# A change to a kernel

A Trainium2 kernel in raw Bass. Each change is traced through the code before it is run; then its result is given, and at the end why.

## The inputs

From the reference program:

~~~python
kernel_name = 'mk_vit_tower_d2_tok_img1024_r4_2649e9'
~~~

The reference program's inputs, by name, type and shape:

~~~text
x: float32 [16, 3, 96, 96]
L0_tok_W: float32 [256, 768]
L0_tok_b: float32 [256]
L0_tok_cls_token: float32 [1, 1, 256]
L0_tok_pos_embed: float32 [1, 37, 256]
L0_attn_w_kv_down: float32 [256, 128]
L0_attn_w_kv_up: float32 [128, 2048]
L0_attn_w_q: float32 [256, 1024]
L0_attn_w_out: float32 [1024, 256]
L0_ffn_gate_w: float32 [8, 256]
L0_ffn_w_gate: float32 [8, 1024, 256]
L0_ffn_w_up: float32 [8, 1024, 256]
L0_ffn_w_down: float32 [8, 256, 1024]
L1_attn_ln1_g: float32 [256]
L1_attn_ln1_b: float32 [256]
L1_attn_Wq: float32 [256, 1024]
L1_attn_Wk: float32 [256, 1024]
L1_attn_Wv: float32 [256, 1024]
L1_attn_Wo: float32 [1024, 256]
L1_attn_ln2_g: float32 [256]
L1_attn_ln2_b: float32 [256]
L1_attn_Wf1: float32 [256, 1024]
L1_attn_Wf2: float32 [1024, 256]
L1_ffn_norm_scale: float32 [256]
L1_ffn_w_router: float32 [8, 256]
L1_ffn_w_up: float32 [8, 1024, 256]
L1_ffn_w_down: float32 [8, 256, 512]
~~~

## The kernel

This version passes the check below. Parts that the changes do not touch are left out, as marked.

~~~python
from contextlib import ExitStack
import concourse.bass as bass
from concourse import mybir
ALU = mybir.AluOpType
ACT = mybir.ActivationFunctionType
AXX = mybir.AxisListType.X
F32 = mybir.dt.float32
F32R = mybir.dt.float32r
BF16 = mybir.dt.bfloat16
U32 = mybir.dt.uint32
P = 128
IMAGES, D, SEQ = 16, 256, 37
TOK = IMAGES * SEQ
KD = D // P
NG, TG = IMAGES // 2, 2 * SEQ
GROUPS = [(TG * g, TG) for g in range(NG)]
TILES = [(t, min(P, TOK - t)) for t in range(0, TOK, P)]
NT = len(TILES)
EARLY = 2 * P
MEETS = [(t0 // TG, (t0 + size - 1) // TG) for t0, size in TILES]
PARTS = [sum(b - a + 1 for a, b in MEETS[:i]) for i in range(NT + 1)]
HALF = TOK // 2
PD = 768
KP = PD // P
HEADS, DH = 16, 64
HD = HEADS * DH
KH = HD // P
RANK = 128
HU = 8
UNITS = NG * HEADS // HU
LAG = 3
NPM = LAG + 1
EXPERTS = 8
GE = NG * EXPERTS
PICKS = SEQ // EXPERTS * 2
# ... lines 36 to 39 left out
DF = 1024
KF = DF // P
BLOCKS = (2 * TOK + EXPERTS * (P - 1)) // P
LEVELS = -(-TOK // P)
EPS_LN, EPS_RMS, EPS_DEN = 1e-5, 1e-6, 1e-6
SCALE = DH ** -0.5
MASKED = -1e30
W0 = 2 * KD * I0 + K0 * D
W1 = KD * 2 * I1 + K1 * D
BANK = 512
CONST = {}
# ... lines 51 to 57 left out
NCONST = _at
GAIN1, BIAS1, GAIN2, BIAS2, NSCALE = range(5)
VALUE_PIECES = [sum(PARTS[f + 1] - PARTS[f] for f in range(i % 2, i + 1, 2)) for i in range(NT)]
def tiles_of(g):
    return [i for i in range(NT) if MEETS[i][0] <= g <= MEETS[i][1]]
def batches(tiles):
    return [range(i, min(i + 2, len(tiles))) for i in range(0, len(tiles), 2)]
def column_pieces(t0, n):
    out = []
    if t0 < BANK:
        w = min(n, BANK - t0)
        out.append((lambda m: m, lambda m: t0, 0, w))
    if t0 + n > BANK:
        a = max(t0, BANK)
        out.append((lambda m: 2, lambda m: a - BANK + m * (TOK - BANK), a - t0, t0 + n - a))
    return out
def vit_tower(nc, patches_a, patches_b, tok_w, places, add_a, add_b, w_q, w_kvd, w_kvu, w_out, gate_w, w_e0,
              l1_wq, l1_wk, l1_wv, l1_wo, l1_wf1, l1_wf2, params, router, w_e1, consts, out):
    with ExitStack() as ctx:
        base = (nc.sbuf_base + 31) // 32 * 32
        end = nc.sbuf_usable_end
        def put(name, shape, offset, dt=F32):
            size = 4
            for n in shape[1:]:
                size *= n
            return nc.alloc_sbuf_tensor_at(name, shape, dt, offset=offset), offset + (size + 31) // 32 * 32
        def sem(name):
            return ctx.enter_context(nc.semaphore(name))
# ... lines 86 to 98 left out
            s_, at = put(f"stat{n}", [P, 8, 12], at)
            stat.append(s_)
        att_small, at = put("att_small", [P, 2, NPM, 3, HU], at)
        rsm, at = put("rsm", [P, 4, 8 * 8], at)
        idx_u, at = put("idx_u", [P, NT, 8], at, U32)
        picks, at = put("picks", [P, 6, NT * 8], at)
        g_rows, at = put("g_rows", [P, 4, NT * 8], at)
        rows_at = at
        h, r_ = put("h", [P, NT, D], at)
        x, r_ = put("x", [P, NT, D], r_)
        h2, r_ = put("h2", [P, NT, D], rows_at)
        z, r_ = put("z", [P, NT, D], r_)
        xa_hi, _ = put("xa_hi", [P, KD, TOK], r_, F32R)
        nrm, at = put("nrm", [P, NT, D], r_)
        xt_a, at = put("xt_a", [P, KD, TOK], at)
        xt_b, at = put("xt_b", [P, KD, TOK], at)
        xb_hi, _ = put("xb_hi", [P, KD, TOK], at - 2 * ((KD * TOK * 4 + 31) // 32 * 32), F32R)
        xa_lo, _ = put("xa_lo", [P, KD, TOK], at - 2 * ((KD * TOK * 4 + 31) // 32 * 32), F32R)
        lat_hi, lat_at = put("lat_hi", [P, 1, TOK], at - (KD * TOK * 4 + 31) // 32 * 32, F32R)
        lat_lo, _ = put("lat_lo", [P, 1, TOK], lat_at, F32R)
        xb_lo, _ = put("xb_lo", [P, KD, TOK], at - (KD * TOK * 4 + 31) // 32 * 32, F32R)
        rank, at = put("rank", [P, 6, NT * EXPERTS], at)
        pos, at = put("pos", [P, 2, NT], at, U32)
        bounds, at = put("bounds", [P, 2, EXPERTS], at, mybir.dt.int32)
        B = at
        qt, at = put("qt", [P, KH, TOK], at)
        kt, at = put("kt", [P, KH, TOK], at)
        v, at = put("v", [P, NG, HD], at)
        pm, at = put("pm", [P, NPM, HU * TG], at)
        pt, at = put("pt", [P, 2, HU * TG], at)
        B_end = at
        b = B
        d_idx, b = put("d_idx", [P, P * PICKS], b, F32R)
        xe, _ = put("xe", [P, D], b)
        onehot, b = put("onehot", [P, PARTS[NT], P], b)
        d_pick, b = put("d_pick", [P, 2, P], b)
        aff, b = put("aff", [P, 96], b)
        xin, b = put("xin", [P, KD, EXPERTS * P], b)
        spread, b = put("spread", [P, EXPERTS, TOK], b, F32R)
        hid0, b = put("hid0", [P, 3, K0, P], b)
        sg0, b = put("sg0", [P, 2, BANK], b)
        xe_hi, b = put("xe_hi", [P, D], b, F32R)
        xe_lo, b = put("xe_lo", [P, D], b, F32R)
        slot2_at = b
        assert b + W0 * 4 <= B_end, (b + W0 * 4, B_end)
        b = B
        xblk, b = put("xblk", [P, D], B + 32 * 1024)
# ... lines 146 to 160 left out
        zeros, _ = put("zeros", [P, BLOCKS + 2, D], B + KH * TOK * 2 * 4)
# ... lines 162 to 164 left out
        C = at
# ... lines 166 to 169 left out
        wq0_lo, _ = put("wq0_lo", [P, KD, HD], C, F32R)
# ... lines 171 to 180 left out
        E = at
        v_rows, _ = put("v_rows", [P, 2, HD], E)
# ... lines 183 to 220 left out
        addp, _ = put("addp", [SEQ, 2, D], B)
        ps = ctx.enter_context(nc.psum_tensor("ps", [P, 8, BANK], F32))
        def const(name, rows=P):
            a, z_ = CONST[name]
            return cst[0:rows, a:z_]
# ... lines 226 to 235 left out
            def __init__(self, name, two=False):
                self.made, self.added = sem(name + "_made"), sem(name + "_added")
                self.var, self.rstd = sem(name + "_var"), sem(name + "_rstd")
                if two:
                    self.var2, self.rstd2 = sem(name + "_var2"), sem(name + "_rstd2")
                self.normed, self.turned, self.xt = sem(name + "_normed"), sem(name + "_turned"), sem(name + "_xt")
        r_tok, r_out0, r_mid, r_out1, r_ffn = [Rows(n, n in ("mid", "ffn"))
                                               for n in ("tok", "out0", "mid", "out1", "ffn")]
# ... lines 244 to 259 left out
        affinity_set, affinity_made, d_ready, picks_made, onehot_set = (
            sem("affinity_set"), sem("affinity_made"), sem("d_ready"), sem("picks_made"), sem("onehot_set"))
# ... lines 262 to 265 left out
        h2t_set, h2_set = sem("h2t_set"), sem("h2_set")
        ffn_made, ffn_act = sem("hidden_made"), sem("hidden_act")
        zeros_set, d_zeroed = sem("zeros_set"), sem("d_zeroed")
        logits1, diff1, exped1, chosen_set, ranked, bounds_set = (
            sem("logits1"), sem("diff1"), sem("exped1"), sem("chosen_set"), sem("ranked"), sem("bounds_set"))
        d_sorted = [sem("d_sorted_low"), sem("d_sorted_high")]
        d_xblk, x_turned, xbt_set = sem("d_xblk"), sem("x_turned"), sem("xbt_set")
        gu1, silu1, hid1_set, down1, y_set, d_y, pos_set, out_set = (
            sem("gu1"), sem("silu1"), sem("hid1_set"), sem("down1"), sem("y_set"), sem("d_y"), sem("pos_set"),
            sem("out_set"))
        w0_high, w0_split, w0_split_up, x0_high, lat_high = (
            sem("w0_high"), sem("w0_split"), sem("w0_split_up"), sem("x0_high"), sem("lat_high"))
        wf_split, ft_split = sem("wf_split"), sem("ft_split")
        w_high, w_split, x_split = sem("w_high"), sem("w_split"), sem("x_split")
        stored = sem("stored")
        d_low, d_high = sem("d_low"), [sem(f"d_high_{i}") for i in range(NT)]
        xs = nc.dram_tensor("xs", ((BLOCKS + 2) * P, D), F32, kind="Internal").ap()
        block = ctx.enter_context(nc.Block())
        @block.sync
        def _(sp):
            def store_blocks(e, e_last):
                first = sp.value_load(bounds[0:1, 0, e:e + 1], min_val=0, max_val=BLOCKS)
                last = sp.value_load(bounds[0:1, 1, e_last:e_last + 1], min_val=1, max_val=BLOCKS)
                with sp.Fori(first, last) as b:
                    sp.wait_ge(y_set, b + 2)
                    sp.dma_start(xs[bass.ds(b * P, P), :], yblk[:]).then_inc(d_y, 16)
                return last
            def place_values(a):
                for i, (t0, size) in enumerate(TILES):
                    sp.wait_ge(a.v, 2 * i + 2)
                    for g in range(MEETS[i][0], MEETS[i][1] + 1):
                        first, last = max(t0, g * TG), min(t0 + size, (g + 1) * TG)
                        sp.dma_start(v[first - g * TG:last - g * TG, g, :], v_rows[first - t0:last - t0, i % 2, :])\
                            .then_inc(a.d_v[i % 2], 16)
                for i in range(NT - 2, NT):
                    sp.wait_ge(a.d_v[i % 2], 16 * VALUE_PIECES[i])
# ... lines 302 to 321 left out
            sp.dma_start(slot0[0][:], w_e0[0]).then_inc(d_e0[0], 16)
            sp.wait_ge(r_out0.made, NT)
            sp.dma_start(slot0[2][:], w_e0[2]).then_inc(d_e0[2], 16)
            for e in range(3, EXPERTS):
# ... lines 326 to 339 left out
            for n in range(4):
                store_blocks(n, n)
                sp.dma_start(slot1[n][:], w_e1[n + 4]).then_inc(d_e1[n], 16)
            for e, e_last in ((4, EXPERTS - 2), (EXPERTS - 1, EXPERTS - 1)):
                blocks_end = store_blocks(e, e_last)
                sp.wait_ge(d_y, 16 * blocks_end + 16)
                sp.sem_inc(stored, 1)
            for i in range(NT - 1):
                sp.wait_ge(out_set, i + 1)
                sp.dma_start(out[i * P:(i + 1) * P, :], orow[:, i, :]).then_inc(d_final, 16)
            sp.wait_ge(d_final, 16 * NT)
        MID_BANKS = [0, 1, 2, 3, 6]
        def half(c):
            return slice(c * HALF, (c + 1) * HALF)
        def chunks(w):
            width = w.shape[2]
            return [(k, slice(c, min(c + BANK, width))) for k in range(w.shape[1]) for c in range(0, width, BANK)]
        def in_parts(w, x, blocks, cols, tokens, x_first=False):
            pairs = [(wp[:, k, cols], xp[:, k, tokens]) for k in range(blocks)
                     for wp, xp in ((w[0], x[0]), (w[0], x[1]), (w[1], x[0]))]
            return [(b, a) for a, b in pairs] if x_first else pairs
        def turned_tile(i, size):
            return ps[:, 4 + i % 2, 0:KD * P].rearrange("p (k n) -> p k n", k=KD)[:, :, 0:size]
        WF_CHUNKS = sum(len(chunks(w)) for w, _, _ in parts_f)
        wf_chunks = [(part, k, cols) for part in parts_f for k, cols in chunks(part[0])]
# ... lines 365 to 380 left out
        def values0(i, n):
            return in_parts(parts0[2][1:], (lat_hi, lat_lo), 1, slice(HD + n * BANK, HD + (n + 1) * BANK),
                            slice(TILES[i][0], sum(TILES[i])), x_first=True)
        def values1(i, n):
            return in_parts(parts1[2][1:], (xb_hi, xb_lo), KD, slice(n * BANK, (n + 1) * BANK),
                            slice(TILES[i][0], sum(TILES[i])), x_first=True)
        def place(n):
            return n % 2 * 4 + n // 2
        def job_result(j, dst):
            return ps[0:dst.shape[0], j % 8, 0:dst.shape[1]]
        @block.tensor
        def _(pe):
            def rows(r, tiles, product, src, step_lag=4, first=0, scores=None, ring=range(4)):
                n = len(tiles)
                for s in range(n + step_lag):
# ... lines 396 to 399 left out
                    if s >= step_lag:
                        i = s - step_lag
                        pe.wait_ge(r.normed, i + 1)
                        if i >= 2:
                            pe.wait_ge(r.xt, i - 1)
                        turn(src[0:tiles[i][1], i, :], tiles[i][1], 4 + i % 2).then_inc(r.turned, 1)
                        if scores is not None and i >= 1:
                            pe.wait_ge(r.xt, i)
# ... lines 408 to 411 left out
            def router_scores(xt, weights, spans, made):
                def scores(i):
                    for n, (t0, size) in enumerate(spans):
                        if sum(TILES[i]) - TILES[i][1] < t0 + size <= sum(TILES[i]):
                            for k in range(KD):
                                last = nc.tensor.matmul(ps[0:size, 6, n * EXPERTS:(n + 1) * EXPERTS],
                                                        xt[:, k, t0:t0 + size], weights[:, k, :],
                                                        start=(k == 0), stop=(k == KD - 1))
                            last.then_inc(made, 1)
                return scores
            def turn(src, size, bank):
                for k in range(KD):
                    last = nc.tensor.transpose(ps[:, bank, k * P:k * P + size], src[:, k * P:(k + 1) * P],
                                               ident[0:size, 0:size])
                return last
            def projections(a, jobs, deps):
                for j, (operands, _) in enumerate(jobs):
                    if j in deps:
                        for s, n in deps[j]:
                            pe.wait_ge(s, n)
                    if j >= 8:
                        pe.wait_ge((a.by_act, a.by_dve)[j % 2], (j - 8) // 2 + 1)
                    n = len(operands)
                    for k, (lhs, rhs) in enumerate(operands):
                        last = nc.tensor.matmul(job_bank(j, lhs, rhs), lhs, rhs, start=(k == 0), stop=(k == n - 1))
                    last.then_inc(a.made, 1)
            def job_bank(j, lhs, rhs):
                return ps[0:lhs.shape[1], j % 8, 0:rhs.shape[1]]
            def attention(a, values, out_rows, tiles, product):
                for s in range(UNITS + LAG + 1):
                    if s < 2 * NT:
                        if s >= 1:
                            pe.wait_ge(a.v, s)
                        operands = values(s // 2, s % 2)
                        for k, (lhs, rhs) in enumerate(operands):
                            last = nc.tensor.matmul(ps[0:TILES[s // 2][1], 7, :], lhs, rhs, start=(k == 0),
                                                    stop=(k == len(operands) - 1))
                        last.then_inc(a.v_made, 1)
                    if s < UNITS:
                        if s >= 2:
                            pe.wait_ge(a.masked, s - 1)
                        gs, hs = s * HU // HEADS, s * HU % HEADS
                        for n in range(HU):
                            m, r = (hs + n) // 2, (hs + n) % 2 * DH
                            cols = slice(gs * TG, (gs + 1) * TG)
                            last = nc.tensor.matmul(
                                ps[0:TG, 2 * (s % 2) + n % 2, n // 2 * TG:(n // 2 + 1) * TG],
                                qt[r:r + DH, m, cols], kt[r:r + DH, m, cols], start=True, stop=True)
                        last.then_inc(a.scored, 1)
                    u = s - LAG - 1
                    g, h0 = u * HU // HEADS, u * HU % HEADS
                    if u >= 0:
                        pe.wait_ge(a.pt, u + 1)
                        for i in tiles_of(g):
                            pe.wait_ge(a.d_v[i % 2], 16 * VALUE_PIECES[i])
                        if u >= 1:
                            pe.wait_ge(a.y, u)
                        for n in range(HU):
                            r = n % 2 * DH
                            last = nc.tensor.matmul(
                                ps[r:r + DH, 6, n // 2 * TG:(n // 2 + 1) * TG],
                                v[0:TG, g, (h0 + n) * DH:(h0 + n + 1) * DH],
                                pt[0:TG, u % 2, place(n) * TG:(place(n) + 1) * TG], start=True, stop=True)
                        last.then_inc(a.y_made, 1)
                    u = s - LAG
                    if 0 <= u < UNITS:
                        pe.wait_ge(a.p, u + 1)
                        if u >= 1:
                            pe.wait_ge(a.pt, u)
                        for n in range(HU):
                            last = nc.tensor.transpose(
                                ps[0:TG, 4 + n // 4, (n % 4) * TG:(n % 4 + 1) * TG],
                                pm[0:TG, u % NPM, n * TG:(n + 1) * TG], ident[0:TG, 0:TG])
                        last.then_inc(a.pt_made, 1)
                    i = s - UNITS
                    if i >= 0:
                        pe.wait_ge(a.masked, UNITS - 1 + i // 2 if i < 2 else UNITS)
                        pe.wait_ge(a.y, units_before(sum(tiles[i])))
                        product(i, ps[0:tiles[i][1], i, 0:D]).then_inc(out_rows.made, 1)
            def units_before(token):
                return -(-token // TG) * (HEADS // HU)
            def product_of(lhs, rhs, blocks, tiles):
                def product(s, dst):
                    t0, size = tiles[s]
                    for k in range(blocks):
                        last = nc.tensor.matmul(dst, lhs[:, k, t0:t0 + size], rhs[:, k, :],
                                                start=(k == 0), stop=(k == blocks - 1))
                    return last
                return product
            pe.wait_ge(d_tok, 16)
            def patch_rows(i, dst):
                t0, size = TILES[i]
                if t0 in (0, EARLY):
                    pe.wait_ge(d_pat[t0 // EARLY], 16)
                if i == NT - 1:
                    pe.wait_ge(d_const, 16)
                src, t = (pat_a, t0) if t0 < EARLY else (pat_b, t0 - EARLY)
                for k in range(KP):
                    nc.tensor.matmul(dst, src[:, k, t:t + size], wtok[:, k, :], start=(k == 0), stop=False)
                if i == 0:
                    pe.wait_ge(addp_set, 1)
                return nc.tensor.matmul(dst, place_of[:, t0:t0 + size], addp[:, 0, :], start=False, stop=True)
# ... lines 514 to 525 left out
            def residual(tiles):
                for i in tiles:
                    t0, size = TILES[i]
                    for m in range(KD):
                        for bank, col, off, w in column_pieces(t0, size):
                            bk = bank(m)
                            nc.tensor.matmul(ps[:, bk, col(m):col(m) + w], h[0:size, i, m * P:(m + 1) * P],
                                             ident[0:size, off:off + w], start=fresh[bk], stop=False,
                                             skip_group_check=True)
                            fresh[bk] = False
            residual(range(0, 2))
            pe.wait_ge(affinity_set, 1)
            nc.tensor.transpose(ps[0:GE, 7, 0:TG], rsm[0:TG, 2, :], ident[0:TG, 0:TG]).then_inc(affinity_made, 1)
            residual(range(2, 4))
            pe.wait_ge(d_ready, 1)
            for n in range(2):
                nc.tensor.matmul(ps[:, 4 + n, :], ones_r[0:GE, :], d_idx[0:GE, n * BANK:(n + 1) * BANK],
                                 start=True, stop=True)
            for n in range(2):
                last = nc.tensor.matmul(ps[:, 6, n * EXPERTS:(n + 1) * EXPERTS], d_pick[0:GE, n, :],
                                        const("same_expert", GE), start=True, stop=True)
            last.then_inc(picks_made, 1)
            residual(range(4, NT))
            pe.wait_ge(onehot_set, 1)
            for g in range(NG):
                bank = 4 + g % 4
                if g >= 4:
                    pe.wait_ge((xin_act, xin_dve)[g % 2], (g - 4) // 2 + 1)
                tiles = tiles_of(g)
                for k in range(KD):
                    for i in tiles:
                        size = TILES[i][1]
                        last = nc.tensor.matmul(ps[:, bank, k * P:(k + 1) * P], x[0:size, i, k * P:(k + 1) * P],
                                                onehot[0:size, PARTS[i] + g - MEETS[i][0], :],
                                                start=(i == tiles[0]), stop=(i == tiles[-1]))
                last.then_inc(gathered, 1)
            pe.wait_ge(xin_act, NG // 2)
            pe.wait_ge(xin_dve, NG // 2)
            def gate_up0(n, e, half, i=None):
                if e is None or e >= 1:
                    pe.wait_ge(hid0_set, 2 * (e if e is not None else i) + half - 1)
                for w in range(2):
                    for m in range(4):
                        for k in range(KD):
                            a = (w * KD + k) * I0 + (half * 4 + m) * P
                            rhs = (xin[:, k, e * P:(e + 1) * P] if e is not None
                                   else xin[:, k, bass.ds(i * P, P)])
                            last = nc.tensor.matmul(ps[:, 4 + 2 * half + w, m * P:(m + 1) * P],
                                                    slot0[n][:, a:a + P], rhs, start=(k == 0), stop=(k == KD - 1))
                last.then_inc(gu0, 1)
            def down_product0(n, done):
                pe.wait_ge(hid0_set, 2 * done)
                for k in range(K0):
                    a = 2 * KD * I0 + k * D
                    last = nc.tensor.matmul(ps[:, 3, 0:D], hid0[:, n, k, :], slot0[n][:, a:a + D],
                                            start=(k == 0), stop=(k == K0 - 1))
                last.then_inc(down0, 1)
            def combine0(e, done):
                pe.wait_ge(xe_set, done)
                for m in range(KD):
                    for bank, col, off, w in column_pieces(0, TOK):
                        rhs = spread[:].rearrange("p e t -> p (e t)")[:, bass.ds(e * TOK + off, w)]
                        for part in (xe_hi, xe_lo):
                            last = nc.tensor.matmul(ps[:, bank(m), col(m):col(m) + w], part[:, m * P:(m + 1) * P],
                                                    rhs, start=False, stop=False, skip_group_check=True)
                last.then_inc(comb0, 1)
# ... lines 592 to 595 left out
            with pe.Fori(0, 2) as i:
                for n in (1, 2, 0):
                    e = 3 * i + (n if n else 3)
                    pe.wait_ge(d_e0[n], 16 * i + (16 if n else 32))
                    gate_up0(n, None, 0, e)
                    down_product0((n + 2) % 3, e)
# ... lines 602 to 610 left out
            def h2_rows(s, dst):
                if s == 0:
                    pe.wait_ge(h2t_set, 3)
                t0, size = TILES[s]
                for k in range(KD):
                    last = nc.tensor.transpose(dst[:, k * P:(k + 1) * P], xt_a[:, k, t0:t0 + size], ident)
                return last
# ... lines 618 to 629 left out
            pe.wait_ge(r_out1.xt, NT)
            pe.wait_ge(wf_split, WF_CHUNKS)
            for j in range(2 * KF):
                c, m = j // KF, j % KF
                if j % KF == 0:
                    pe.wait_ge(x_split, NT + (NT if c else 3))
                if j >= 8:
                    pe.wait_ge(ffn_act, j - 7)
# ... lines 638 to 642 left out
            def ffn_rows(i, dst):
                t0, size = TILES[i]
                pe.wait_ge(ffn_act, 2 * KF if i == NT - 1 else KF + 1 + i)
                pe.wait_ge(ft_split, KF if t0 + size <= HALF else 2 * KF)
                pairs = [(fp[:, k, t0:t0 + size], wp[:, 0, k * D:(k + 1) * D]) for k in range(KF)
                         for fp, wp in ((ft_hi, wf2_hi), (ft_lo, wf2_hi), (ft_hi, wf2_lo))]
                for k, (lhs, rhs) in enumerate(pairs):
                    last = nc.tensor.matmul(dst, lhs, rhs, start=(k == 0), stop=(k == len(pairs) - 1))
                return last
            rows(r_ffn, TILES, ffn_rows, xn1, scores=router_scores(xt_b, rw, TILES, logits1))
            pe.wait_ge(chosen_set, 1)
            for f in range(NT):
                nc.tensor.matmul(ps[:, 4, (f + 1) * EXPERTS:(NT + 1) * EXPERTS].rearrange("p (i e) -> p i e", e=EXPERTS),
                                 ones_bf[:], chosen[:, f * EXPERTS:(f + 1) * EXPERTS].unsqueeze(1)
                                 .broadcast_to([P, NT - f, EXPERTS]), start=(f == 0), stop=False,
                                 skip_group_check=True)
            nc.tensor.matmul(ps[:, 4, 0:NT * EXPERTS], before_bf[:], chosen[:], start=False, stop=True,
                             skip_group_check=True).then_inc(ranked, 1)
            def turn_block(landed):
                pe.wait_ge(d_xblk, landed)
                turn(xblk, P, 2).then_inc(x_turned, 1)
            pe.wait_ge(bounds_set, 1)
            turn_block(16)
            ends = [pe.value_load(bounds[0:1, 1, e:e + 1], min_val=1, max_val=BLOCKS) for e in range(EXPERTS)]
            for e in range(EXPERTS):
                n = e % 4
                pe.wait_ge(d_e1[n], 16 * (e // 4) + 16)
                with pe.Fori(0 if e == 0 else ends[e - 1], ends[e]) as b:
                    pe.wait_ge(xbt_set, b + 1)
                    for half_ in range(2):
                        for w in range(2):
                            for m in range(2):
                                for k in range(KD):
                                    a = k * 2 * I1 + w * I1 + (2 * half_ + m) * P
                                    last = nc.tensor.matmul(ps[:, 4 + 2 * half_ + w, m * P:(m + 1) * P],
                                                            slot1[n][:, a:a + P], xbt[:, k, :],
# ... lines 679 to 690 left out
        def _(act):
            def turned(r, tiles, dst, gain=None, bias=None):
                for i, (t0, size) in enumerate(tiles):
                    act.wait_ge(r.turned, i + 1)
                    src = ps[:, 4 + i % 2, 0:KD * P].rearrange("p (k n) -> p k n", k=KD)[:, :, 0:size]
                    if gain is None:
                        last = nc.scalar.activation(dst[:, :, t0:t0 + size], src, ACT.Copy)
                    for k in range(KD if gain is not None else 0):
                        if bias is None:
                            last = nc.scalar.activation(dst[:, k, t0:t0 + size], src[:, k, :], ACT.Copy,
                                                        scale=par[:, k, gain:gain + 1])
                        else:
                            last = nc.scalar.activation(dst[:, k, t0:t0 + size], src[:, k, :], ACT.Identity,
                                                        scale=par[:, k, gain:gain + 1],
                                                        bias=par[:, k, bias:bias + 1])
                    last.then_inc(r.xt, 1)
            def attention(a, softmax):
                for s in range(UNITS + LAG + 1):
                    if s < 2 * NT:
                        i, n = s // 2, s % 2
                        act.wait_ge(a.v_made, s + 1)
                        if i >= 2 and n == 0:
                            act.wait_ge(a.d_v[i % 2], 16 * VALUE_PIECES[i - 2])
                        nc.scalar.activation(v_rows[0:TILES[i][1], i % 2, n * BANK:(n + 1) * BANK],
                                             ps[0:TILES[i][1], 7, :], ACT.Copy).then_inc(a.v, 1)
                    if s < UNITS:
                        if not softmax and s % 2 == 1:
                            if s == 1:
                                act.wait_ge(d_ffn, 32)
                            (w, hi, _), k, cols = wf_chunks[s // 2]
                            nc.scalar.activation(hi[:, k, cols], w[:, k, cols], ACT.Copy).then_inc(w_high, 1)
                    u = s - LAG - 1
                    if u >= 0:
                        g, m0 = u * HU // HEADS, u * HU % HEADS // 2
                        act.wait_ge(a.y_made, u + 1)
                        nc.scalar.activation(
                            qt[:, m0:m0 + HU // 2, g * TG:(g + 1) * TG],
                            ps[:, 6, 0:4 * TG].rearrange("p (m n) -> p m n", m=4), ACT.Copy).then_inc(a.y, 1)
                    if softmax and 1 <= s <= UNITS:
                        w = s - 1
                        act.wait_ge(a.shifted, w + 1)
                        nc.scalar.activation(pm[0:TG, w % NPM, :], pm[0:TG, w % NPM, :], ACT.Exp).then_inc(a.expd, 1)
                    u = s - LAG
                    if 0 <= u < UNITS:
                        act.wait_ge(a.pt_made, u + 1)
                        if u >= 2:
                            act.wait_ge(a.y_made, u - 1)
                        nc.scalar.activation(
                            pt[0:TG, u % 2, :].rearrange("p (b n) -> p b n", b=2),
                            ps[0:TG, 4:6, 0:4 * TG], ACT.Copy).then_inc(a.pt, 1)
            def high_parts(part, done):
                w, hi, _ = part
                for k, cols in chunks(w):
                    nc.scalar.activation(hi[:, k, cols], w[:, k, cols], ACT.Copy).then_inc(done, 1)
            act.wait_ge(d_qkv, 48)
            for part in parts0:
                high_parts(part, w0_high)
            for i, (t0, size) in enumerate(TILES):
                act.wait_ge(r_tok.turned, i + 1)
                nc.scalar.activation(xa_hi[:, :, t0:t0 + size], turned_tile(i, size), ACT.Copy).then_inc(x0_high, 1)
            for j in range(2):
                act.wait_ge(a0.made, j + 1)
                dst = jobs0[j][1]
                nc.scalar.activation(dst, job_result(j, dst), ACT.Copy).then_inc(lat_high, 1)
            act.wait_ge(a0.by_act, 1)
            for j in range(2, len(jobs0), 2):
                act.wait_ge(a0.made, j + 1)
                dst = jobs0[j][1]
                nc.scalar.activation(dst, job_result(j, dst), ACT.Copy).then_inc(a0.by_act, 1)
            attention(a0, True)
            turned(r_out0, TILES, xt_a)
            act.wait_ge(shifted0, 1)
            nc.scalar.activation(rsm[0:TG, 1, :], rsm[0:TG, 0, :], ACT.Exp).then_inc(exped0, 1)
            def xin_view(g, k):
                return xin[:, k, :].rearrange("p (e b j) -> p b e j", e=EXPERTS, b=IMAGES)[:, 2 * g:2 * g + 2]
            for g in range(0, NG, 2):
                act.wait_ge(gathered, g + 1)
                for k in range(KD):
                    last = nc.scalar.activation(
                        xin_view(g, k), ps[:, 4 + g % 4, k * P:(k + 1) * P].rearrange(
                            "p (b e j) -> p b e j", b=2, e=EXPERTS), ACT.Copy)
                last.then_inc(xin_act, 1)
            for half_ in range(2):
                act.wait_ge(gu0, half_ + 1)
                nc.scalar.activation(sg0[:, half_, :], ps[:, 4 + 2 * half_, :], ACT.Silu).then_inc(silu0, 1)
            def silus(e):
                for half_ in range(2):
                    act.wait_ge(gu0, 2 * e + half_ + 1)
                    act.wait_ge(hid0_set, 2 * e + half_ - 1)
                    nc.scalar.activation(sg0[:, half_, :], ps[:, 4 + 2 * half_, :], ACT.Silu).then_inc(silu0, 1)
            with act.Fori(1, EXPERTS - 1) as e:
                silus(e)
# ... lines 783 to 789 left out
            act.wait_ge(comb0, EXPERTS)
            nc.scalar.activation(xt_a[:, 0, 0:BANK], ps[:, 0, :], ACT.Copy).then_inc(h2t_set, 1)
            nc.scalar.activation(xt_a[:, :, BANK:TOK],
                                 ps[:, 2, 0:2 * (TOK - BANK)].rearrange("p (m n) -> p m n", m=2),
                                 ACT.Copy).then_inc(h2t_set, 1)
            act.wait_ge(d_par, 64)
            for i, (_, size) in enumerate(TILES):
                act.wait_ge(r_mid.made, i + 1)
                nc.scalar.activation(h2[0:size, i, :], ps[0:size, MID_BANKS[i], 0:D], ACT.Copy).then_inc(h2_set, 1)
            turned(r_mid, TILES, xt_b, GAIN1, BIAS1)
            for j in range(len(jobs1)):
# ... lines 801 to 818 left out
            def load_block(row):
                src = xs[bass.ds(row, P), :] if not isinstance(row, int) else xs[row:row + P, :]
                act.dma_start(xblk[:], src).then_inc(d_xblk, 16)
            def scaled_block():
                for k in range(KD):
                    last = nc.scalar.activation(xbt[:, k, :], ps[:, 2, k * P:(k + 1) * P], ACT.Copy,
                                                scale=par[:, k, NSCALE:NSCALE + 1])
                last.then_inc(xbt_set, 1)
# ... lines 827 to 846 left out
        def _(dve):
            steps = [0]
            def link(ins):
                steps[0] += 1
                ins.then_inc(dve_step, 1)
                dve.wait_ge(dve_step, steps[0])
            def split_x(r):
                for i, (t0, size) in enumerate(TILES):
                    dve.wait_ge(r.xt, i + 1)
                    link(nc.vector.tensor_copy(xb_hi[:, :, t0:t0 + size], xt_b[:, :, t0:t0 + size]))
                    nc.vector.tensor_tensor(xb_lo[:, :, t0:t0 + size], xt_b[:, :, t0:t0 + size],
                                            xb_hi[:, :, t0:t0 + size].bitcast(F32), ALU.subtract).then_inc(x_split, 1)
# ... lines 859 to 872 left out
            def normalise(dst, src, tiles, i, s_):
                size = tiles[i][1]
                return nc.vector.tensor_scalar(dst[0:size, i, :], src[0:size, i, :], s_[0:size, i, 6:7],
                                               s_[0:size, i, 9:10], ALU.subtract, ALU.mult)
# ... lines 877 to 897 left out
            def attention(a, softmax):
                mask = const("addmask" if softmax else "mulmask", TG)
                for s in range(UNITS + 1):
                    if s < UNITS:
                        b = s % NPM
                        probs = pm[0:TG, b, :]
                        probs3 = probs.rearrange("p (h t) -> p h t", h=HU)
                        dve.wait_ge(a.scored, s + 1)
                        if s >= NPM:
                            dve.wait_ge(a.pt_made, s - NPM + 1)
                        for n in range(2):
                            dst = probs3[:, 4 * n:4 * n + 4, :]
                            src = ps[0:TG, 2 * (s % 2) + n, 0:4 * TG].rearrange("p (h t) -> p h t", h=4)
                            over = mask.unsqueeze(1).broadcast_to([TG, 4, TG])
                            if softmax:
                                last = nc.vector.scalar_tensor_tensor(dst, src, SCALE, over, ALU.mult, ALU.add)
                            else:
                                last = nc.vector.tensor_tensor(dst, src, over, ALU.mult)
                        last.then_inc(a.masked, 1)
                        dve.wait_ge(a.masked, s + 1)
                        if softmax:
                            nc.vector.tensor_reduce(att_small[0:TG, 0, b, 0, :], probs3, AXX, ALU.max)\
                                .then_inc(a.maxed, 1)
                        else:
                            link(nc.vector.tensor_reduce(att_small[0:TG, 1, b, 0, :], probs3, AXX, ALU.add))
                            link(nc.vector.tensor_scalar(att_small[0:TG, 1, b, 1, :], att_small[0:TG, 1, b, 0, :],
                                                         EPS_DEN, None, ALU.max))
                            nc.vector.reciprocal(att_small[0:TG, 1, b, 2, :], att_small[0:TG, 1, b, 1, :])\
                                .then_inc(a.summed, 1)
                    if softmax and s >= 1:
                        b = (s - 1) % NPM
                        dve.wait_ge(a.expd, s)
                        link(nc.vector.tensor_reduce(att_small[0:TG, 0, b, 1, :],
                                                     pm[0:TG, b, :].rearrange("p (h t) -> p h t", h=HU), AXX, ALU.add))
                        nc.vector.reciprocal(att_small[0:TG, 0, b, 2, :], att_small[0:TG, 0, b, 1, :])\
                            .then_inc(a.summed, 1)
# ... lines 934 to 940 left out
            def low_parts0():
                n = 0
                for w, hi, lo in parts0[:2]:
                    for k, cols in chunks(w):
                        n += 1
                        dve.wait_ge(w0_high, n)
                        nc.vector.tensor_tensor(lo[:, k, cols], w[:, k, cols], hi[:, k, cols].bitcast(F32),
                                                ALU.subtract).then_inc(w0_split, 1)
            rows(r_tok, TILES, h, None, x, stat[0], low_parts0)
            for i, (t0, size) in enumerate(TILES):
                dve.wait_ge(x0_high, i + 1)
                nc.vector.tensor_tensor(xa_lo[:, :, t0:t0 + size], turned_tile(i, size),
                                        xa_hi[:, :, t0:t0 + size].bitcast(F32), ALU.subtract).then_inc(r_tok.xt, 1)
            for j in range(2):
                dve.wait_ge(lat_high, j + 1)
# ... lines 956 to 964 left out
            nc.vector.tensor_copy(before_bf[:], const("before"))
# ... lines 966 to 973 left out
            nc.vector.tensor_tensor(r3[0], lg, small.unsqueeze(2).broadcast_to([TG, NG, EXPERTS]),
                                    ALU.subtract).then_inc(shifted0, 1)
            dve.wait_ge(exped0, 1)
            link(nc.vector.tensor_reduce(small, r3[1], AXX, ALU.add))
# ... lines 978 to 999 left out
                                        val.unsqueeze(1).broadcast_to([GE, NG, 2 * PICKS]), ALU.mult)
            for n in range(2):
                shape = [GE, NG, EXPERTS, PICKS]
                last = nc.vector.tensor_tensor(
                    d_idx[0:GE, :].rearrange("p (g a e j) -> p g a e j", g=NG, a=2, e=EXPERTS)[:, :, n],
                    ident[0:GE, 0:GE].rearrange("p (g e) -> p g e", g=NG).unsqueeze(3).broadcast_to(shape),
                    tokens[:, n * PICKS:(n + 1) * PICKS].unsqueeze(1).unsqueeze(1).broadcast_to(shape), ALU.mult)
            last.then_inc(d_ready, 1)
            dve.wait_ge(picks_made, 1)
            link(nc.vector.tensor_copy(picks[:, 4, 0:2 * EXPERTS], ps[:, 6, 0:2 * EXPERTS]))
            for i, (_, size) in enumerate(TILES):
                a, b = MEETS[i]
                last = nc.vector.tensor_scalar(
                    onehot[0:size, PARTS[i]:PARTS[i + 1], :].rearrange("p n c -> p (n c)"),
                    ps[0:size, 4:6, :].rearrange("p b n -> p (b n)")[:, a * P:(b + 1) * P],
                    const("token_of_row", size)[:, i:i + 1], None, ALU.is_equal)
            last.then_inc(onehot_set, 1)
            for g in range(1, NG, 2):
                dve.wait_ge(gathered, g + 1)
                for k in range(KD):
                    last = nc.vector.tensor_copy(
                        xin[:, k, :].rearrange("p (e b j) -> p b e j", e=EXPERTS, b=IMAGES)[:, 2 * g:2 * g + 2],
                        ps[:, 4 + g % 4, k * P:(k + 1) * P].rearrange("p (b e j) -> p b e j", b=2, e=EXPERTS))
                last.then_inc(xin_dve, 1)
            for e in range(EXPERTS):
                nc.vector.tensor_scalar(spread[:, e, :], const("tokens"), picks[:, 4, e:e + 1], None,
                                        ALU.is_equal).then_inc(spread_set, 1)
            for e in range(EXPERTS + 1):
                for half_ in range(2):
                    if e < EXPERTS:
                        dve.wait_ge(silu0, 2 * e + half_ + 1)
                        if e >= 3:
                            dve.wait_ge(down0, e - 2)
                        nc.vector.tensor_tensor(
                            hid0[:, e % 3, 4 * half_:4 * half_ + 4, :].rearrange("p k t -> p (k t)"),
# ... lines 1035 to 1047 left out
            for s in range(len(parts) + 2):
# ... lines 1049 to 1057 left out
                if s >= 2:
                    dve.wait_ge(r_mid.rstd2, s - 1)
                    for i in parts[s - 2]:
                        normalise(nrm, z, TILES, i, stat[3]).then_inc(r_mid.normed, 1)
            split_x(r_mid)
            for j, (_, dst) in enumerate(jobs1):
# ... lines 1064 to 1073 left out
            for j in range(2 * KF):
# ... lines 1075 to 1077 left out
                nc.vector.tensor_tensor(ft_lo[:, m, cols], ft[:, m, cols], ft_hi[:, m, cols].bitcast(F32),
                                        ALU.subtract).then_inc(ft_split, 1)
            for s in range(len(parts) + 2):
                if s < len(parts):
# ... lines 1082 to 1189 left out
        def _(pool):
            for s_ in stat:
                nc.gpsimd.memset(s_[:], 1.0).then_inc(stats_set, 1)
            nc.gpsimd.memset(neg_half[:], -0.5).then_inc(stats_set, 1)
            pool.wait_ge(stats_set, len(stat) + 1)
            def roots(var, rstd, tiles, s_):
                for n in range(len(batches(tiles))):
                    root(n, tiles, var, rstd, s_)
            def root(n, tiles, var, rstd, s_):
                b = batches(tiles)[n]
                pool.wait_ge(var, n + 1)
                nc.gpsimd.tensor_tensor(s_[:, b[0]:b[-1] + 1, 9], s_[:, b[0]:b[-1] + 1, 8],
                                        neg_half[:].broadcast_to([P, len(b)]), ALU.pow).then_inc(rstd, 1)
            def attention(a, softmax):
                shape = [TG, HU, TG]
                for s in range(UNITS + 2):
                    if not softmax and s % 2 == 0 and s >= 2:
                        (w, hi, lo), k, cols = wf_chunks[s // 2 - 1]
                        pool.wait_ge(w_high, 6 * KD + s // 2)
                        nc.gpsimd.tensor_tensor(lo[:, k, cols], w[:, k, cols], hi[:, k, cols].bitcast(F32),
                                                ALU.subtract).then_inc(wf_split, 1)
                    if s >= 2:
                        b = (s - 2) % NPM
                        p3 = pm[0:TG, b, :].rearrange("p (h t) -> p h t", h=HU)
                        pool.wait_ge(a.summed, s - 1)
                        nc.gpsimd.tensor_tensor(p3, p3, att_small[0:TG, 0 if softmax else 1, b, 2, :].unsqueeze(2)
                                                .broadcast_to(shape), ALU.mult).then_inc(a.p, 1)
                    if softmax and s < UNITS:
                        p3 = pm[0:TG, s % NPM, :].rearrange("p (h t) -> p h t", h=HU)
                        pool.wait_ge(a.maxed, s + 1)
                        nc.gpsimd.tensor_tensor(p3, p3, att_small[0:TG, 0, s % NPM, 0, :].unsqueeze(2)
                                                .broadcast_to(shape), ALU.subtract).then_inc(a.shifted, 1)
            def low_parts(part, before, made, done):
                w, hi, lo = part
                for n, (k, cols) in enumerate(chunks(w)):
                    pool.wait_ge(made, before + n + 1)
                    nc.gpsimd.tensor_tensor(lo[:, k, cols], w[:, k, cols], hi[:, k, cols].bitcast(F32),
                                            ALU.subtract).then_inc(done, 1)
            roots(r_tok.var, r_tok.rstd, TILES, stat[0])
            low_parts(parts0[2], len(chunks(wkvd)) + len(chunks(wq0)), w0_high, w0_split_up)
            attention(a0, True)
            roots(r_out0.var, r_out0.rstd, TILES, stat[1])
            def two(r, s_a, s_b):
                n = len(batches(TILES))
                for s in range(n + 1):
                    if s < n:
                        root(s, TILES, r.var, r.rstd, s_a)
                    if s >= 1:
                        root(s - 1, TILES, r.var2, r.rstd2, s_b)
            low_parts(parts1[0], 0, w_high, w_split)
            low_parts(parts1[1], 2 * KD, w_high, w_split)
            two(r_mid, stat[2], stat[3])
            low_parts(parts1[2], 4 * KD, w_high, w_split)
            attention(a1, False)
            roots(r_out1.var, r_out1.rstd, TILES, stat[4])
            two(r_ffn, stat[5], stat[0])
            pool.wait_ge(d_zeroed, 16)
            pool.wait_ge(pos_set, 1)
            for n in range(2):
                for i, (_, size) in enumerate(TILES):
# ... lines 1250 to 1253 left out
            for n, done in enumerate((d_low, None)):
                pool.wait_ge(stored, n + 1)
                for i, (_, size) in enumerate(TILES):
                    nc.gpsimd.indirect_dma_start(
# ... lines 1258 to 1264 left out
    def put(name, value):
        a, b = CONST[name]
        c[0:value.shape[0], a:b] = value
# ... lines 1268 to 1281 left out
def kernel(**inputs):
# ... lines 1283 to 1288 left out
    def blocks(w):
        return np.ascontiguousarray(w.reshape(-1, P, w.shape[-1]).transpose(1, 0, 2))
# ... lines 1291 to 1300 left out
    E = EXPERTS
# ... lines 1302 to 1323 left out
    args = [nc.dram_tensor(k, v.shape, _mybir.dt.from_np(v.dtype), kind="ExternalInput").ap()
            for k, v in arrays.items()]
    args.append(nc.dram_tensor("out_rows", (TOK, D), F32, kind="ExternalOutput").ap())
# ... lines 1327 to 1330 left out
~~~

## The check

Each version is built for the chip and then run in the instruction-level simulator with its race detector on. The run must end, and the outputs must be finite and agree with the reference within bounds. A version can fail by a data race, a semaphore race, a deadlock, NaN or inf, wrong values, a read of memory that it has not written, or a refusal by the build. The simulator fills memory that was never written with NaN and refuses most reads of bytes that still belong to an earlier tile.

## Change 1, to the kernel above

~~~diff
--- before.py
+++ after.py
@@ -108,6 +108,8 @@
         x, r_ = put("x", [P, NT, D], r_)
         h2, r_ = put("h2", [P, NT, D], rows_at)
         z, r_ = put("z", [P, NT, D], r_)
+        x_hi, _ = put("x_hi", [P, NT, D], r_, F32R)
+        x_lo, _ = put("x_lo", [P, NT, D], r_ - NT * D * 4, F32R)
         xa_hi, _ = put("xa_hi", [P, KD, TOK], r_, F32R)
         nrm, at = put("nrm", [P, NT, D], r_)
         xt_a, at = put("xt_a", [P, KD, TOK], at)
@@ -130,7 +132,7 @@
         b = B
         d_idx, b = put("d_idx", [P, P * PICKS], b, F32R)
         xe, _ = put("xe", [P, D], b)
-        onehot, b = put("onehot", [P, PARTS[NT], P], b)
+        onehot, b = put("onehot", [P, PARTS[NT], P], b, F32R)
         d_pick, b = put("d_pick", [P, 2, P], b)
         aff, b = put("aff", [P, 96], b)
         xin, b = put("xin", [P, KD, EXPERTS * P], b)
@@ -275,7 +277,7 @@
             sem("out_set"))
         w0_high, w0_split, w0_split_up, x0_high, lat_high = (
             sem("w0_high"), sem("w0_split"), sem("w0_split_up"), sem("x0_high"), sem("lat_high"))
-        wf_split, ft_split = sem("wf_split"), sem("ft_split")
+        wf_split, ft_split, xg_high, xg_split = sem("wf_split"), sem("ft_split"), sem("xg_high"), sem("xg_split")
         w_high, w_split, x_split = sem("w_high"), sem("w_split"), sem("x_split")
         stored = sem("stored")
         d_low, d_high = sem("d_low"), [sem(f"d_high_{i}") for i in range(NT)]
@@ -349,6 +351,7 @@
                 sp.dma_start(out[i * P:(i + 1) * P, :], orow[:, i, :]).then_inc(d_final, 16)
             sp.wait_ge(d_final, 16 * NT)
         MID_BANKS = [0, 1, 2, 3, 6]
+        GATHER_BANKS = [7, 6, 4, 5]
         def half(c):
             return slice(c * HALF, (c + 1) * HALF)
         def chunks(w):
@@ -546,18 +549,22 @@
                                         const("same_expert", GE), start=True, stop=True)
             last.then_inc(picks_made, 1)
             residual(range(4, NT))
-            pe.wait_ge(onehot_set, 1)
+            pe.wait_ge(xg_split, NT)
             for g in range(NG):
-                bank = 4 + g % 4
+                bank = GATHER_BANKS[g % 4]
                 if g >= 4:
                     pe.wait_ge((xin_act, xin_dve)[g % 2], (g - 4) // 2 + 1)
                 tiles = tiles_of(g)
+                pe.wait_ge(onehot_set, tiles[-1] + 1 if g < 2 else NT)
                 for k in range(KD):
                     for i in tiles:
                         size = TILES[i][1]
-                        last = nc.tensor.matmul(ps[:, bank, k * P:(k + 1) * P], x[0:size, i, k * P:(k + 1) * P],
-                                                onehot[0:size, PARTS[i] + g - MEETS[i][0], :],
-                                                start=(i == tiles[0]), stop=(i == tiles[-1]))
+                        for part in (x_hi, x_lo):
+                            last = nc.tensor.matmul(ps[:, bank, k * P:(k + 1) * P],
+                                                    part[0:size, i, k * P:(k + 1) * P],
+                                                    onehot[0:size, PARTS[i] + g - MEETS[i][0], :],
+                                                    start=(i == tiles[0] and part is x_hi),
+                                                    stop=(i == tiles[-1] and part is x_lo))
                 last.then_inc(gathered, 1)
             pe.wait_ge(xin_act, NG // 2)
             pe.wait_ge(xin_dve, NG // 2)
@@ -662,8 +669,8 @@
                 pe.wait_ge(d_xblk, landed)
                 turn(xblk, P, 2).then_inc(x_turned, 1)
             pe.wait_ge(bounds_set, 1)
+            ends = [pe.value_load(bounds[0:1, 1, e:e + 1], min_val=1, max_val=BLOCKS) for e in range(EXPERTS)]
             turn_block(16)
-            ends = [pe.value_load(bounds[0:1, 1, e:e + 1], min_val=1, max_val=BLOCKS) for e in range(EXPERTS)]
             for e in range(EXPERTS):
                 n = e % 4
                 pe.wait_ge(d_e1[n], 16 * (e // 4) + 16)
@@ -759,6 +766,9 @@
                 nc.scalar.activation(dst, job_result(j, dst), ACT.Copy).then_inc(a0.by_act, 1)
             attention(a0, True)
             turned(r_out0, TILES, xt_a)
+            for i, (_, size) in enumerate(TILES):
+                act.wait_ge(r_out0.normed, i + 1)
+                nc.scalar.activation(x_hi[0:size, i, :], x[0:size, i, :], ACT.Copy).then_inc(xg_high, 1)
             act.wait_ge(shifted0, 1)
             nc.scalar.activation(rsm[0:TG, 1, :], rsm[0:TG, 0, :], ACT.Exp).then_inc(exped0, 1)
             def xin_view(g, k):
@@ -767,7 +777,7 @@
                 act.wait_ge(gathered, g + 1)
                 for k in range(KD):
                     last = nc.scalar.activation(
-                        xin_view(g, k), ps[:, 4 + g % 4, k * P:(k + 1) * P].rearrange(
+                        xin_view(g, k), ps[:, GATHER_BANKS[g % 4], k * P:(k + 1) * P].rearrange(
                             "p (b e j) -> p b e j", b=2, e=EXPERTS), ACT.Copy)
                 last.then_inc(xin_act, 1)
             for half_ in range(2):
@@ -1009,17 +1019,16 @@
             link(nc.vector.tensor_copy(picks[:, 4, 0:2 * EXPERTS], ps[:, 6, 0:2 * EXPERTS]))
             for i, (_, size) in enumerate(TILES):
                 a, b = MEETS[i]
-                last = nc.vector.tensor_scalar(
+                nc.vector.tensor_scalar(
                     onehot[0:size, PARTS[i]:PARTS[i + 1], :].rearrange("p n c -> p (n c)"),
                     ps[0:size, 4:6, :].rearrange("p b n -> p (b n)")[:, a * P:(b + 1) * P],
-                    const("token_of_row", size)[:, i:i + 1], None, ALU.is_equal)
-            last.then_inc(onehot_set, 1)
+                    const("token_of_row", size)[:, i:i + 1], None, ALU.is_equal).then_inc(onehot_set, 1)
             for g in range(1, NG, 2):
                 dve.wait_ge(gathered, g + 1)
                 for k in range(KD):
                     last = nc.vector.tensor_copy(
                         xin[:, k, :].rearrange("p (e b j) -> p b e j", e=EXPERTS, b=IMAGES)[:, 2 * g:2 * g + 2],
-                        ps[:, 4 + g % 4, k * P:(k + 1) * P].rearrange("p (b e j) -> p b e j", b=2, e=EXPERTS))
+                        ps[:, GATHER_BANKS[g % 4], k * P:(k + 1) * P].rearrange("p (b e j) -> p b e j", b=2, e=EXPERTS))
                 last.then_inc(xin_dve, 1)
             for e in range(EXPERTS):
                 nc.vector.tensor_scalar(spread[:, e, :], const("tokens"), picks[:, 4, e:e + 1], None,
@@ -1229,6 +1238,11 @@
             low_parts(parts0[2], len(chunks(wkvd)) + len(chunks(wq0)), w0_high, w0_split_up)
             attention(a0, True)
             roots(r_out0.var, r_out0.rstd, TILES, stat[1])
+            pool.wait_ge(r_out0.turned, NT)
+            for i, (_, size) in enumerate(TILES):
+                pool.wait_ge(xg_high, i + 1)
+                nc.gpsimd.tensor_tensor(x_lo[0:size, i, :], x[0:size, i, :], x_hi[0:size, i, :].bitcast(F32),
+                                        ALU.subtract).then_inc(xg_split, 1)
             def two(r, s_a, s_b):
                 n = len(batches(TILES))
                 for s in range(n + 1):
~~~

### Trace

1. The diff, in order.
- `x_hi` (F32R) is placed at `r_`, and `x_lo` (F32R) at `r_ - NT * D * 4`.
- `onehot` becomes F32R at the same size.
- Semaphores `xg_high` and `xg_split` are new.
- `GATHER_BANKS = [7, 6, 4, 5]` replaces `4 + g % 4` in the PE, ACT and DVE code.
- The PE gather waits on `xg_split` at NT, then on `onehot_set` per group, and multiplies two parts.
- The PE `ends` loads move ahead of `turn_block(16)`.
- ACT writes `x_hi` after `turned(r_out0, ...)`.
- DVE increments `onehot_set` once per tile.
- Pool writes `x_lo` after the `r_out0` roots.

2. Addresses. TOK = 592, so NT = 5, with sizes 128 four times and then 80. One `[P, NT, D]` buffer is 5120 bytes, a multiple of 32. `h` is at rows_at, and `x` is at rows_at + 5120. `h2` and `z` repeat those places, so `r_` = rows_at + 10240. Hence `x_hi` lies exactly on `nrm` (and on `xa_hi`, 4736 bytes), and `x_lo` lies exactly on `x` and `z`. No space is added. The suspicion is that `x_lo` destroys `x` while something still reads it.

3. Readers of `x`. The transposes of `r_out0` read it on PE, and Pool has `pool.wait_ge(r_out0.turned, NT)`. ACT reads `x[0:size, i, :]` for `x_hi`, and Pool waits `xg_high, i + 1` per tile. The gather formerly read `x` and now reads only the parts. Pool itself reads `x` and writes the same element at the same address, as the in-place `p3` operations do. Each core serves its own partitions, so no cross-core read exists. For i = 0, a mid tile 2 and tile 4 (80 rows), the same rows are read and written. The printed `residual` reads `h`. The `rows` bodies are partly left out; nothing printed reads `x` later. The overwrite is ordered.

4. Can ACT write `x_hi` over live bytes? `xa_hi` was read by DVE for `xa_lo` and by the PE projections. ACT has since passed `attention(a0, True)`, whose `y_made` increments follow those projections in PE order, and PE's consumption of `xt` followed the DVE subtract. `nrm` is written by the printed code only in the mid normalise. That comes after PE has finished the gather: DVE waits `gathered` up to 8 at g = 7. The same wait covers `z` written over `x_lo`. Pool's reads of `x_hi` precede `xg_split` 5, which PE awaits before any gather. Closed.

5. Was `x` written before ACT reads it? `act.wait_ge(r_out0.normed, i + 1)` names the DVE normalise of tile i. All rows that PE reads, `part[0:size, i, ...]`, are written: 128 for tiles 0 to 3 and 80 for tile 4. No unwritten row is read.

6. Operand rules. Both matmul operands are now F32R: `x_hi` from an ACT write, `x_lo` from a Pool subtract like `low_parts`, and `onehot` from a DVE `is_equal` like `spread`. Pool touches SBUF only. The output is 128 fp32 columns inside one bank. All operands start at partition 0. The onehot values 0 and 1 are exact, and the high and low parts together restore x closely, so values stay within the same scheme as `combine0`.

7. Accumulation flags. For g = 1, tiles are [0, 1]. The sequence is hi tile 0 with start, lo tile 0, hi tile 1, lo tile 1 with stop. For g = 2, tiles are [1]: hi starts, lo stops. For g = 7, tiles are [4]: the same. The k = 1 start clears the written bits of the bank, as the Trainium skill's PSUM page says, but the k = 0 columns are already complete and their data remains. No open group is damaged.

8. `onehot_set` counts. MEETS is (0,1), (1,3), (3,5), (5,6), (6,7), so PARTS is 0, 2, 5, 8, 10, 12. g = 0 needs tile 0 and waits for 1. g = 1 needs tiles 0 and 1 and waits for 2. From g = 2 the wait is 5. All increments are from DVE in order, so no other increment can meet the waits. Whether a left-out line also waits on `onehot_set` cannot be seen.

9. Bank collisions. While PE writes for g = 0 and 1, DVE may still read `ps[0:size, 4:6, :]` for tiles 1 to 4. PE writes bank 7 and then 6, so banks differ. Bank 6 was read by the `picks` copy, which is a `link`, completed before tile 0's onehot. Bank 7 held the affinity transpose. Its consumer must precede `d_ready`, which derives from it, and DVE finishes in order before `onehot_set` 1 (those lines are partly left out). g = 2 writes bank 4 and g = 3 bank 5, only after `onehot_set` 5, so DVE has left both.

10. Reuse of the banks. g = 4 writes bank 7 after `xin_act` 1, which is ACT's copy of g = 0 from `GATHER_BANKS[0]` = 7. g = 5 writes 6 after `xin_dve` 1, DVE's copy of g = 1. g = 6 writes 4 after `xin_act` 2, g = 7 writes 5 after `xin_dve` 2. Readers use the same table. Afterwards PE waits `NG // 2` on both before `gate_up0` takes banks 4 to 7. All four agree.

11. Deadlock? PE's gather needs Pool's `xg_split` 5, which needs `r_out0.turned` 5 and `xg_high` 5. `turned` comes from PE rows ahead of the gather, fed by DVE normalises whose roots Pool has already issued. ACT's `xg_high` comes after its own `turned` loop and needs only `normed`. DVE's wait for `exped0` is merely later, since ACT reaches it without needing DVE beyond `shifted0`. No edge leads back. Pool's later `low_parts` comes behind the new loop, and nothing before the gather on PE is shown to need it.

12. The moved `ends`. `value_load` still follows `pe.wait_ge(bounds_set, 1)`, so `bounds` is written. `turn_block(16)` waits for ACT's DMA, which needs nothing from the loads. The same eight registers are live through the expert loop. Order and values hold.

13. Two semaphores are added. The full count cannot be formed from the printed lines, but the visible ones stand below the 256 on the core, of which some are reserved.

14. Weighing. No fault was found. The riskiest new access is Pool's `x_lo` written over `x`, closed by `pool.wait_ge(r_out0.turned, NT)` with `pool.wait_ge(xg_high, i + 1)`. Next is the early write of banks 7 and 6, closed by the `link` on `picks` and the per-tile `onehot_set`. Residual doubt lies in the omitted lines. The forecast is a pass.

Verdict before the run: it passes the check (chance of passing: 87 in 100).

### Result

The version passed the check.

## Why change 1 passed

A near version failed with a data race:

~~~text
PsumBankConflict: PSUM bank conflict (core 0): PE WRITE(ps) and the earlier DVE READ(ps) both use PSUM bank 4, partitions 0-31, and nothing orders them: the earlier instruction is DVE instruction #182 and engine PE is only synchronized with DVE instructions through #180.
[cut]
~~~

From that version to this one:

~~~diff
--- before.py
+++ after.py
@@ -352,4 +352,5 @@
             sp.wait_ge(d_final, 16 * NT)
         MID_BANKS = [0, 1, 2, 3, 6]
+        GATHER_BANKS = [7, 6, 4, 5]
         def half(c):
             return slice(c * HALF, (c + 1) * HALF)
@@ -551,9 +552,9 @@
             pe.wait_ge(xg_split, NT)
             for g in range(NG):
-                bank = 4 + g % 4
+                bank = GATHER_BANKS[g % 4]
                 if g >= 4:
                     pe.wait_ge((xin_act, xin_dve)[g % 2], (g - 4) // 2 + 1)
                 tiles = tiles_of(g)
-                pe.wait_ge(onehot_set, tiles[-1] + 1)
+                pe.wait_ge(onehot_set, tiles[-1] + 1 if g < 2 else NT)
                 for k in range(KD):
                     for i in tiles:
@@ -777,5 +778,5 @@
                 for k in range(KD):
                     last = nc.scalar.activation(
-                        xin_view(g, k), ps[:, 4 + g % 4, k * P:(k + 1) * P].rearrange(
+                        xin_view(g, k), ps[:, GATHER_BANKS[g % 4], k * P:(k + 1) * P].rearrange(
                             "p (b e j) -> p b e j", b=2, e=EXPERTS), ACT.Copy)
                 last.then_inc(xin_act, 1)
@@ -1028,5 +1029,5 @@
                     last = nc.vector.tensor_copy(
                         xin[:, k, :].rearrange("p (e b j) -> p b e j", e=EXPERTS, b=IMAGES)[:, 2 * g:2 * g + 2],
-                        ps[:, 4 + g % 4, k * P:(k + 1) * P].rearrange("p (b e j) -> p b e j", b=2, e=EXPERTS))
+                        ps[:, GATHER_BANKS[g % 4], k * P:(k + 1) * P].rearrange("p (b e j) -> p b e j", b=2, e=EXPERTS))
                 last.then_inc(xin_dve, 1)
             for e in range(EXPERTS):
~~~

The change could most easily have broken where the gather starts before DVE has finished building `onehot`. DVE reads `ps[0:size, 4:6, :]` in columns `a*P:(b+1)*P`. Tiles 0, 1 and 2 touch bank 4, and tiles 2, 3 and 4 touch bank 5.

`onehot_set` now rises once per tile, so g = 0 starts at 1 and g = 1 at 2, with later tiles still being read. `GATHER_BANKS = [7, 6, 4, 5]` sends these two groups to banks 7 and 6. From g = 2, `else NT` demands all five increments before bank 4 or 5 is written. Both xin readers use the same table.

The near version wrote `4 + g % 4` after `tiles[-1] + 1`, so g = 0 entered bank 4 after tile 0 alone. The message's #180 and #182 are likely tiles 0 and 2, the last being the final bank 4 reader. The kernel before the change used bank 4 too, but its single `onehot_set` increment followed the last tile.

The rule comes from the message and the PSUM page: accesses of two engines to one bank and quadrant must be ordered, whatever the columns. The page says the chip raises a collision error rather than stalling.

The in-place `x_lo` is kept safe by the waits on `r_out0.turned` and `xg_high`.

The trace in hindsight. The forecast was right. Step 9 decided it: different banks for g = 0 and 1, and all five tiles awaited before banks 4 and 5. Step 10 confirmed the reuse counts.

Step 11 holds. The new ACT loop waits for `r_out0.normed` up to 5, but ACT's own `turned` loop before it already implies those counts, since PE waits for `r.normed` before each transpose. They do not depend on `exped0`, so no cycle follows.

Step 9's bank 7 reader, step 3's other readers of `x` and step 8's other waits on `onehot_set` rested on left-out lines; the pass settles them for the simulator only. Step 13 gave an impression, not a count; the build accepted the total.

To carry over. When one final semaphore increment is split per tile so that PE can start early, list which PSUM banks the remaining tiles still read. Check that each early matmul group writes a different bank, and that every reader of its result uses the same bank table.
